# A change to a kernel

A Trainium2 kernel in raw Bass. Each change is traced through the code before it is run; then its result is given, and at the end why.

## The inputs

From the reference program:

~~~python
kernel_name = 'mk_prb_d1_jaxref_r4_e43d69'
_drawn_inputs = setup_inputs
def setup_inputs(seed: int=0):
    np.random.seed(seed)
    _w = jnp.asarray
    def _L0_attn_setup():
        import jax, jax.numpy as jnp
        import numpy as np
        import math
        D_MODEL = 256
        NUM_HEADS = 16
        D_HEAD = D_MODEL // NUM_HEADS
        N_FREQ = D_HEAD // 2 + 1
        COMPRESSION_RATIO = 0.5
        def _spectral_filter(t, mask):
            tf = jnp.fft.rfft(t, axis=-1)
            tf = tf * mask
            return jnp.fft.irfft(tf, n=t.shape[-1], axis=-1).astype(t.dtype)
        key = jax.random.key(seed)
        k_x, k_qkv, k_out, k_b, k_m = jax.random.split(key, 5)
        B, S = (2, 512)
        x = jax.random.normal(k_x, (B, S, D_MODEL), dtype=jnp.float32)
        w_qkv = jax.random.normal(k_qkv, (D_MODEL, 3 * D_MODEL), dtype=jnp.float32) / math.sqrt(D_MODEL)
        w_out = jax.random.normal(k_out, (D_MODEL, D_MODEL), dtype=jnp.float32) / math.sqrt(D_MODEL)
        b_out = jax.random.normal(k_b, (D_MODEL,), dtype=jnp.float32) * 0.01
        init_logit = math.log(COMPRESSION_RATIO / (1.0 - COMPRESSION_RATIO))
        mask_logits = init_logit + 0.1 * jax.random.normal(k_m, (N_FREQ,), dtype=jnp.float32)
        return {'x': x, 'w_qkv': w_qkv, 'w_out': w_out, 'b_out': b_out, 'mask_logits': mask_logits}
    _L0_attn_in = _L0_attn_setup()
    def _L0_ffn_setup():
        import jax, jax.numpy as jnp
        import numpy as np
        import math
        BETA = 0.9
        THRESHOLD = 1.0
        NUM_STEPS = 5
        ALPHA = 2.0
        @jax.custom_vjp
        def spike_fn(u):
            return (u > 0).astype(u.dtype)
        def _spike_fwd(u):
            return (spike_fn(u), u)
        def _spike_bwd(u, g):
            s = jnp.pi / 2.0 * ALPHA * u
            return (g * (ALPHA / 2.0) / (1.0 + s * s),)
        spike_fn.defvjp(_spike_fwd, _spike_bwd)
        key = jax.random.key(seed)
        k1, k2, k3 = jax.random.split(key, 3)
        n_embd = 256
        x = jax.random.normal(k1, (4, 512, n_embd), dtype=jnp.float32)
        W_fc = jax.random.normal(k2, (4 * n_embd, n_embd), dtype=jnp.float32) / math.sqrt(n_embd)
        W_proj = jax.random.normal(k3, (n_embd, 4 * n_embd), dtype=jnp.float32) / math.sqrt(4 * n_embd)
        return {'x': x, 'W_fc': W_fc, 'W_proj': W_proj}
    _L0_ffn_in = _L0_ffn_setup()
    _d = {'L0_attn_x': _L0_attn_in['x'], 'L0_attn_w_qkv': _L0_attn_in['w_qkv'], 'L0_attn_w_out': _L0_attn_in['w_out'], 'L0_attn_b_out': _L0_attn_in['b_out'], 'L0_attn_mask_logits': _L0_attn_in['mask_logits'], 'L0_ffn_W_fc': _L0_ffn_in['W_fc'], 'L0_ffn_W_proj': _L0_ffn_in['W_proj']}
    _x0 = _d['L0_attn_x']
    _d['L0_attn_x'] = jax.random.normal(jax.random.fold_in(jax.random.key(seed), 1), (2, 2048, 256), dtype=_x0.dtype)
    del _x0
    return _d
def setup_inputs(seed=0):
    import zlib
    import numpy as np
    out = dict(_drawn_inputs(seed))
    spreads = {}
    factors = {'L0_attn_b_out': 7.009, 'L0_attn_mask_logits': 35.705}
    for name, (base, spread) in spreads.items():
        noise = np.random.default_rng([zlib.crc32(name.encode()), seed]).standard_normal(out[name].shape)
        drawn = base * np.exp(spread * noise) if base else spread * noise
        out[name] = jnp.asarray(drawn.astype(out[name].dtype))
    for name, factor in factors.items():
        out[name] = (out[name] * factor).astype(out[name].dtype)
    return out
~~~

## The kernel

This version passes the check below. Parts that the changes do not touch are left out, as marked.

~~~python
from contextlib import ExitStack
import numpy as np
import concourse.bass as bass
from concourse import mybir
P = 128
B, S, D = 2, 2048, 256
H, DH = 16, 16
F = 4 * D
NF = DH // 2 + 1
TOK = B * S
KC = D // P
NT = TOK // P
TB = S // P
BLK = 512
NB = TOK // BLK
KT = BLK // P
QB = 2 * H * DH // P
FC = F // P
HALF = S // 2
ROWS = 4 * DH + 2
UNITS = 2 * TB
STEPS = 2 * TB
LEAD = 8
FIRST_MAX = 2 * (UNITS - LEAD)
ALONE = STEPS * (B * H - 1) + LEAD
LAG = 2
# ... lines 27 to 33 stand in the diff
SPIKES = 5
BETA = 0.9
EPS = 1e-5
SCALE = float(DH) ** -0.5
# ... lines 38 to 43 left out
def build(nc, x, wqk, wv, wout, bout, logits, wfc, wproj, basis, eye, out):
    with ExitStack() as ctx:
        def sb(name, shape, dt=F32):
            return ctx.enter_context(nc.sbuf_tensor(name, shape, dt))
        def sem(name):
            return ctx.enter_context(nc.semaphore(name))
        qk_dram = nc.dram_tensor("qk_scratch", [2, H, 2, DH, TOK], F32, kind="Internal").ap()
# ... lines 51 to 53 left out
        attnT = sb("attnT", [P, KC, TOK])
        counts = sb("counts", [P, NT, D], BF16)
        qst = [sb(f"qst{i}", [ROWS, S], F32R) for i in range(2)]
        kst = [sb(f"kst{i}", [ROWS, S], F32R) for i in range(2)]
        qup = sb("qup", [P, S], F32R)
        kup = [sb(f"kup{i}", [P, HALF], F32R) for i in range(2)]
        probs = sb("probs", [P, PS, HALF])
        vst = [sb(f"vst{i}", [P, TB, 32]) for i in range(2)]
        wfc_sb = sb("wfc_sb", [P, KC, F])
        wproj_sb = sb("wproj_sb", [P, FC, D])
        wout_sb = sb("wout_sb", [P, KC, D])
        bout_sb = sb("bout_sb", [P, D])
        ident = sb("ident", [P, P])
        relu_sb = sb("relu_sb", [P, FC, P])
        hid_sb = sb("hid_sb", [P, FC, P])
        y_sb = sb("y_sb", [P, D])
        lif = sb("lif", [P, 7, D])
        o_sb = sb("o_sb", [P, 2, TB // 2, 32])
        o_scaled = sb("o_scaled", [P, TB // 2, 32])
        o_turned = [sb(f"o_turned{i}", [P, D]) for i in range(2)]
        pmax = sb("pmax", [P, TB, 4])
# ... lines 75 to 77 left out
        rden = sb("rden", [P, TB // 2])
        stats = sb("stats", [P, KT, 6])
        meanvar = sb("meanvar", [P, KT, 2])
        rstd = sb("rstd", [P, 5, KT])
        carrier = sb("carrier", [P, 2])
        filt = sb("filt", [P, 3, NF])
# ... lines 84 to 92 stand in the diff
        wqk_raw = early[:, at:at + QB * D].rearrange("p (b d) -> p b d", b=QB)
        at += QB * D
        wqk_sb = early[:, at:at + KC * QB * P].rearrange("p (c e) -> p c e", c=KC)
        at += KC * QB * P
# ... lines 97 to 99 left out
        assert at + 2 * P <= NT * D // 2
        filter_acc = [filter_sb, early[:, at + P:at + 2 * P]]
        ends = [xnT[:, t // 4, (t % 4) * KT * D:(t % 4 + 1) * KT * D].rearrange("p (k d) -> p k d", k=KT) for t in range(NB)]
        ring = ctx.enter_context(nc.psum_tensor("ring", [P, 3, HALF], F32))
# ... lines 104 to 109 stand in the diff
            return ring[:, (4 * (g // 2) + g % 2) % 3, :]
        def unit_slot(g):
            return ring[:, (4 * (g // 2) + 2 + g % 2) % 3, :]
        mx = max_slot.rearrange("p (c e) -> p c e", c=2)
        proj_end = [ring[:, k, :].rearrange("p (k d) -> p k d", k=KT) for k in range(3)]
# ... lines 115 to 120 stand in the diff
        filt_act = sem("filt_act")
        filt_dve = sem("filt_dve")
        fold_done = sem("fold_done")
        fold_taken = sem("fold_taken")
        x_landed = [sem(f"x_landed{i}") for i in range(2)]
        ln_step = sem("ln_step")
        var_ready = sem("var_ready")
        std_ready = sem("std_ready")
        ln_done = sem("ln_done")
        tr_done = sem("tr_done")
        xb_ready = sem("xb_ready")
        xnt_copied = sem("xnt_copied")
# ... lines 133 to 141 stand in the diff
        kup_in = [sem(f"kup_in{i}") for i in range(2)]
        mx_ready = sem("mx_ready")
        mx_taken = sem("mx_taken")
        max_step = sem("max_step")
# ... lines 146 to 163 left out
        out_moved = [[sem(f"out_moved{b}_{half}") for half in range(2)] for b in range(B)]
        end_x = [sem(f"end_x{i}") for i in range(NB)]
# ... lines 166 to 170 left out
        x_blocks = x.rearrange("b (n k p) d -> (b n) p k d", k=KT, p=P)
        out_blocks = out.rearrange("b (n k p) d -> (b n) p k d", k=KT, p=P)
        def use(i, k):
            return USES * i + 2 + k
        DOWN, UP_A, UP_B = range(USES)
        def qk_psum(w):
            return banks[:, w % QK_BANKS, :]
# ... lines 178 to 192 stand in the diff
                    sp.dma_start(zero_dram[r:r + 1, c * HALF:(c + 1) * HALF],
                                 probs[0:1, 3, :]).then_inc(zero_out, 16)
            def store_block(t):
                for w in range(QB):
# ... lines 197 to 204 stand in the diff
                    for dup in range(2):
                        r = (2 * part + dup) * DH
                        sp.dma_start(qst[b][r:r + DH, :].bitcast(F32), qk_dram[0, h, part, :, tok]).then_inc(stack_in[b], 16)
                for dup in range(2):
                    r = dup * 2 * DH
                    src = qk_dram[1, h, :, :, tok].rearrange("r d t -> (r d) t")
                    sp.dma_start(kst[b][r:r + 2 * DH, :].bitcast(F32), src).then_inc(stack_in[b], 16)
            def load_upper_keys(h, b):
                for dup in range(2):
                    r = SIDE + dup * 2 * DH
                    src = qk_dram[1, h, :, :, b * S:(b + 1) * S].rearrange("r d (u c e) -> (r d) u c e", u=2, c=2)
                    sp.dma_start(kup[b][r:r + 2 * DH, :].rearrange("p (u e) -> p u e", u=2).bitcast(F32),
                                 src[:, :, 1, :]).then_inc(kup_in[b], 16)
            def load_upper_queries(h, b, half):
                cols = slice(half * HALF, (half + 1) * HALF)
                for part in range(2):
                    for dup in range(2):
                        r = SIDE + (2 * part + dup) * DH
                        src = qk_dram[0, h, part, :, b * S + half * HALF:b * S + (half + 1) * HALF]
                        sp.dma_start(qup[r:r + DH, cols].bitcast(F32), src).then_inc(qup_in[half], 16)
            def store_shift(n, b, half):
                sp.wait_ge(shift_turned, n + 1)
                cols = slice(half * HALF, (half + 1) * HALF)
                dst = qst[b][4 * DH:ROWS, cols].rearrange("r (t j q) -> r t j q", j=4, q=32)
                for j in range(4):
                    sp.dma_start(dst[:, :, j, :].bitcast(F32), shiftT[32 * j:32 * j + 16, :]).then_inc(shift_in, 16)
            def move_output(i, half):
                n, h, b = 2 * i + half, i // 2, i % 2
                sp.wait_ge(out_turned, n + 1)
                row, col = h * DH % P, b * S + half * HALF
                dst = attnT[row:row + DH, h * DH // P, col:col + HALF].rearrange("e (t j q) -> e t j q", j=4, q=32)
# ... lines 236 to 270 stand in the diff
                    sp.wait_ge(exp_done, STEPS * i + 2)
                    load_stack(h + b, 1 - b)
                    load_upper_keys(h + b, 1 - b)
                    load_upper_queries(h + b, 1 - b, 0)
                if i:
                    move_output(i - 1, 1)
                store_shift(2 * i + 1, b, 1)
                if not last:
                    sp.wait_ge(mx_ready, FIRST_MAX + STEPS * i + LEAD)
                    load_upper_queries(h + b, 1 - b, 1)
                else:
                    sp.wait_ge(misc_full, use(i - 1, UP_B) + 1)
                    for t in range(NB):
                        sp.dma_start(ends[t], x_blocks[t]).then_inc(end_x[t], 16)
                move_output(i, 0)
                if not last:
                    store_shift(2 * i + 2, 1 - b, 0)
# ... lines 288 to 293 left out
            for t in range(NB):
                sp.wait_ge(end_sum, t + 1)
                sp.dma_start(out_blocks[t], ends[t]).then_inc(end_out, 16)
            sp.wait_ge(end_out, 16 * NB)
        @block.gpsimd
        def _(pool):
            pool.memset(probs[0:1, 3, :], 0.0).then_inc(preset, 1)
            pool.wait_ge(preset, 1)
            pool.memset(lif[:, 4, :], 0.0).then_inc(preset, 1)
            for i in range(2):
                pool.wait_ge(preset, 2 + 3 * i)
                pool.memset(kst[i][4 * DH:ROWS, :].bitcast(F32), 1.0).then_inc(preset, 1)
                pool.wait_ge(preset, 3 + 3 * i)
                pool.memset(vst[i][:, :, DH:DH + 1], 1.0).then_inc(preset, 1)
                pool.wait_ge(preset, 4 + 3 * i)
                pool.memset(vst[i][:, :, DH + 1:32], 0.0).then_inc(preset, 1)
            pool.sem_inc(tr_done, 2)
            pool.sem_inc(xnt_copied, 2)
            pool.sem_inc(lo_done, QK_BANKS)
# ... lines 313 to 320 stand in the diff
            with pool.Fori(0, NB // 2) as n:
                for p in range(2):
                    t = 2 * n + p
                    pool.wait_ge(xb_ready, t + 1)
                    pool.tensor_copy(xnT[:, :, bass.ds(t * BLK, BLK)], xb[:, p]).then_inc(xnt_copied, 1)
            def stage_v(h, b, after):
                pool.wait_ge(pv_done, after)
                pool.tensor_copy(vst[b][:, :, 0:DH],
                                 v_all[:, b * TB:(b + 1) * TB, bass.ds(h * DH, DH)]).then_inc(vst_ready, 1)
            pool.wait_ge(v_taken, NB + 1)
# ... lines 331 to 333 left out
            def square(tile, part, k):
                c = slice(part * FC // 2, (part + 1) * FC // 2)
                pool.wait_ge(misc_taken, use(tile - 1, k) + 1)
                pool.tensor_tensor(hid_sb[:, c], relu_sb[:, c], relu_sb[:, c], ALU.mult).then_inc(squared, 1)
            square(0, 0, UP_A)
            def head(h, b, last=False):
# ... lines 340 to 348 left out
                for step in range(1, SPIKES):
# ... lines 350 to 352 left out
                    pool.tensor_tensor(mem, upd, spks[(step + 1) % 2], ALU.subtract).then_inc(lif_step, 1)
# ... lines 354 to 362 left out
                pool.tensor_copy(counts[:, bass.ds(i, 1), :].rearrange("p a d -> p (a d)"), acc).then_inc(lif_done, 1)
# ... lines 364 to 371 left out
        def _(act):
            act.wait_ge(logits_in, 16)
            act.activation(filt[:, 1, :], filt[:, 0, :], ACT.Exp, scale=-1.0).then_inc(filt_act, 1)
            def deviation(t):
                act.wait_ge(var_ready, t + 1)
                act.activation(rstd[:, 1, :], rstd[:, 0, :], ACT.Sqrt).then_inc(std_ready, 1)
            def take_transposed(t, p):
                act.wait_ge(tr_done, t + 1 + 2)
# ... lines 380 to 390 stand in the diff
                               ACT.Copy).then_inc(v_taken, 1)
            deviation(0)
            take_transposed(0, 0)
            act.wait_ge(fold_done, 1)
# ... lines 395 to 413 stand in the diff
                act.wait_ge(pv_done, g + 1)
                act.activation(probs[:, s % PS, :], score_slot(g), ACT.Exp, scale=SCALE).then_inc(exp_done, 1)
            def take_up(tile, part, k):
                act.wait_ge(misc_full, use(tile - 1, k) + 1)
                act.wait_ge(squared, 2 * tile + part + 1)
                act.activation(relu_sb[:, part * FC // 2:(part + 1) * FC // 2, :],
                               misc.rearrange("p (f t) -> p f t", f=FC // 2), ACT.Relu).then_inc(misc_taken, 1)
            def head(h, b, last=False):
                i = 2 * h + b
                for s in range(FIRST, STEPS + FIRST):
                    if s == 10:
                        take_up(i, 1, UP_B)
                    if s == 26:
                        act.wait_ge(misc_full, use(i, DOWN) + 1)
                        act.wait_ge(lif_done, i + 1)
                        act.activation(y_sb[:], misc[:, 0:D], ACT.Copy).then_inc(misc_taken, 1)
                    if s == 34 and not last:
                        take_up(i + 1, 0, UP_A)
# ... lines 432 to 441 stand in the diff
                for b in range(B):
                    head(h, b)
            head(H - 1, 0)
            head(H - 1, 1, last=True)
        @block.tensor
        def _(pe):
            def transpose_block(t, p):
                pe.wait_ge(ln_done, t + 1)
                for c in range(KC):
                    for k in range(KT):
                        mm = pe.transpose(even_slot[:, c * BLK + k * P:c * BLK + (k + 1) * P],
                                          x_norm[:, p, k, c * P:(c + 1) * P], ident[:])
                mm.then_inc(tr_done, 1)
            def fold_filter():
                pe.wait_ge(const_in, 48)
                pe.wait_ge(filt_dve, NF + 2)
                for w in range(QB):
                    for c in range(KC):
                        mm = pe.matmul(odd_slot[:, c * BLK + w * P:c * BLK + (w + 1) * P],
                                       wqk_raw[:, w, c * P:(c + 1) * P], filter_acc[(NF - 1) % 2],
# ... lines 462 to 469 stand in the diff
                pe.wait_ge(xb_ready, t + 1)
                for w in range(QB):
                    pe.wait_ge(lo_done, QB * t + w + 1)
                    for c in range(KC):
                        mm = pe.matmul(qk_psum(w), wqk_sb[:, c, w * P:(w + 1) * P], xb[:, p, c, :],
                                       start=(c == 0), stop=(c == KC - 1))
                        if c == KC - 1:
                            mm.then_inc(qk_ready, 1)
                        if n is not None:
                            first_max(n + 2 * w + c)
            def project_v(t, p, n=None):
                pe.wait_ge(v_taken, t + 1)
                for k in range(KT):
                    for c in range(KC):
                        mm = pe.matmul(odd_slot[:, k * D:(k + 1) * D], xb[:, p, c, k * P:(k + 1) * P], wv_sb[:, c, :],
                                       start=(c == 0), stop=(c == KC - 1))
                        if k == KT - 1 and c == KC - 1:
                            mm.then_inc(v_ready, 1)
                        if n is not None:
                            first_max(n + 2 * k + c)
            def next_transpose(t, p):
                pe.wait_ge(xb_ready, t)
                transpose_block(t, p)
            pe.wait_ge(ident_in, 16)
# ... lines 494 to 517 stand in the diff
                pe.matmul(slot[:, 0:BLK], qst[b][0:SIDE, toks], kst[b][0:SIDE, 2 * part * BLK:(2 * part + 1) * BLK],
                          start=True, stop=True)
                pe.matmul(slot[:, BLK:2 * BLK], qup[SIDE:2 * SIDE, toks], kup[b][SIDE:2 * SIDE, part * BLK:(part + 1) * BLK],
                          start=True, stop=True).then_inc(mx_ready, 1)
            def scores(g, s, b):
                half, kt = s // TB, s % TB
                for c in range(2):
                    q = half * HALF + c * BLK
                    mm = pe.matmul(score_slot(g)[:, c * BLK:(c + 1) * BLK], kst[b][:, kt * P:(kt + 1) * P],
                                   qst[b][:, q:q + BLK], start=True, stop=True)
                mm.then_inc(score_ready, 1)
            def times_v(g, s, b):
                half, kt = s // TB, s % TB
                quarters = probs[:, s % PS, :].rearrange("p (t j q) -> p j t q", j=4, q=32)
                pe.wait_ge(exp_done, g + 1 + 2)
                for j in range(4):
                    mm = pe.matmul(po[32 * j:32 * (j + 1), half * D:(half + 1) * D], vst[b][:, kt, :],
                                   quarters[:, j], start=(kt == 0), stop=(kt == TB - 1))
# ... lines 536 to 538 left out
            def pair(h, b, s, last=False, beside=lambda: None):
                i = 2 * h + b
                g = STEPS * i + s
                ahead = s < LEAD or not last
                mb = b if s < LEAD else 1 - b
# ... lines 544 to 550 stand in the diff
                    pe.wait_ge(qup_in[1], 64 * (i + 2))
                if scored:
                    if s % STEPS == 0:
                        pe.wait_ge(shift_in, 64 * (2 * i + (3 if s else 1)))
                    if s == TB:
# ... lines 556 to 563 left out
                        elif x:
                            pe.wait_ge(exp_done, x + 2)
                        scores(x, x % STEPS, sb_)
# ... lines 567 to 572 stand in the diff
                        pe.wait_ge(mx_taken, taken(g - 1))
                    maxima(g, (s - LEAD) % UNITS, mb)
                if ahead:
                    pe.wait_ge(exp_done, g + 3)
                    maxima(g + 1, (s + 1 - LEAD) % UNITS, mb)
                for v in (s - LAG, s - LAG + 1):
                    if v >= 0 and (v < STEPS or not last):
                        if v % TB == 0:
                            pe.wait_ge(po_taken, 2 * i + v // TB)
                            pe.wait_ge(vst_ready, i + 1 + v // STEPS)
                        times_v(STEPS * i + v, v % STEPS, b if v < STEPS else 1 - b)
            def up(tile, f):
                for c in range(KC):
                    mm = pe.matmul(misc[:, (f % 4) * P:(f % 4 + 1) * P], wfc_sb[:, c, f * P:(f + 1) * P],
                                   xnT[:, c, tile * P:(tile + 1) * P], start=(c == 0), stop=(c == KC - 1))
                return mm
            def down(f):
                return pe.matmul(misc[:, 0:D], hid_sb[:, f, :], wproj_sb[:, f, :],
                                 start=(f == 0), stop=(f == FC - 1))
            def head(h, b, last=False):
                i = 2 * h + b
                def beside(s):
                    if s == 6:
                        up(i, 6)
                    if s == 8:
                        up(i, 7).then_inc(misc_full, 1)
# ... lines 599 to 604 stand in the diff
                    if s == 18:
                        pe.wait_ge(squared, 2 * i + 4)
                        down(4)
# ... lines 608 to 621 left out
                        pe.wait_ge(misc_taken, use(i, UP_B))
                        up(i + 1, 4)
                    if s == 36:
# ... lines 625 to 634 stand in the diff
                    pe.wait_ge(lo_done, QB * NB + QK_BANKS)
                    up(0, 0)
                    up(0, 1)
# ... lines 638 to 645 left out
                pair(0, 0, s, beside=lambda: first_up(s))
            for h in range(H - 1):
                for b in range(B):
# ... lines 649 to 654 stand in the diff
                    pe.wait_ge(end_sum, t - 2)
                for k in range(KT):
                    tok = t * BLK + k * P
                    for c in range(KC):
                        mm = pe.matmul(proj_end[t % 3][:, k, :], attnT[:, c, tok:tok + P], wout_sb[:, c, :],
                                       start=(c == 0), stop=(c == KC - 1))
                mm.then_inc(end_proj, 1)
# ... lines 662 to 670 stand in the diff
                dve.wait_ge(ln_step, base + 1)
                dve.memset(carrier[:, 0:1], 0.0)
                for k in range(KT):
                    last = dve.bn_aggr(meanvar[:, k, :], stats[:, k, :])
# ... lines 675 to 680 stand in the diff
                dve.tensor_tensor(rstd[:, 3, :], rstd[:, 2, :], rstd[:, 2, :], ALU.mult).then_inc(ln_step, 1)
                dve.wait_ge(ln_step, base + 4)
                dve.tensor_tensor(rstd[:, 4, :], rstd[:, 3, :], rstd[:, 0, :], ALU.mult).then_inc(ln_step, 1)
                dve.wait_ge(ln_step, base + 5)
# ... lines 685 to 696 stand in the diff
                dve.wait_ge(filt_dve, 1)
                dve.reciprocal(filt[:, 0, :], filt[:, 2, :]).then_inc(filt_dve, 1)
                dve.wait_ge(filt_dve, 2)
                dve.wait_ge(const_in, 48)
                for f in range(NF):
                    to, gate = filter_acc[f % 2], filt[:, 0, f:f + 1]
                    if f == 0:
                        dve.tensor_scalar(to, basis_sb[:, f, :], gate, None, ALU.mult).then_inc(filt_dve, 1)
                    else:
                        dve.wait_ge(filt_dve, f + 2)
# ... lines 707 to 713 stand in the diff
                unit = (s - LEAD) % UNITS
                tile, first = unit // 2, 2 * (unit % 2)
# ... lines 716 to 729 stand in the diff
                    dve.tensor_reduce(nmax[:], pmax[:, half * 8:half * 8 + 8, :], AX, ALU.max,
                                      negate=True).then_inc(max_step, 1)
                if link == 1:
                    dve.wait_ge(max_step, 2 * n + 1)
                    dve.tensor_copy(shift[:, 0:8].bitcast(F32R), nmax[:]).then_inc(max_step, 1)
                if link == 2:
                    dve.wait_ge(max_step, 2 * n + 2)
                    dve.tensor_tensor(shift[:, 8:16].bitcast(F32R), nmax[:], shift[:, 0:8],
                                      ALU.subtract).then_inc(shift_split, 1)
                if link == 3:
                    dve.wait_ge(shift_split, n + 1)
                    if n:
                        dve.wait_ge(shift_in, 64 * n)
                    else:
                        dve.wait_ge(shift_blank, 1)
# ... lines 745 to 773 stand in the diff
                dve.transpose(o_sb[:, half, :, :].rearrange("p t e -> p (t e)"),
                              po[:, half * D:(half + 1) * D]).then_inc(po_taken, 1)
            def normalise_output(h, b, half):
                n = 2 * (2 * h + b) + half
                dve.wait_ge(po_taken, n + 1)
                dve.reciprocal(rden[:], o_sb[:, half, :, DH]).then_inc(den_ready, 1)
                dve.wait_ge(den_ready, n + 1)
                dve.tensor_tensor(o_scaled[:, :, 0:DH], o_sb[:, half, :, 0:DH],
                                  rden[:, :].rearrange("p (t a) -> p t a", a=1).broadcast_to([P, TB // 2, DH]),
# ... lines 783 to 790 left out
            def end_bias_of(t):
                dve.wait_ge(end_x[t], 16)
                dve.tensor_tensor(ends[t], ends[t], bout_sb[:, :].rearrange("p (k d) -> p k d", k=1).broadcast_to([P, KT, D]),
# ... lines 794 to 801 left out
            def head(h, b, last=False):
                i = 2 * h + b
                for s in range(FIRST, STEPS + FIRST):
                    g = STEPS * i + s
                    if s == TB + LAG:
# ... lines 807 to 809 left out
                    for half, start in ((1, LEAD), (0, LEAD + TB)):
                        if s == start and (half or not last):
                            for link in range(4):
                                split_shift(link, 2 * i + 2 - half, half, FIRST_MAX + g)
                    if s < LEAD or not last:
                        unit_max(g, s)
# ... lines 816 to 822 stand in the diff
                            end_base_of(t)
                    if s == STEPS + LAG + 1:
                        normalise_output(h, b, 1)
# ... lines 826 to 830 left out
            for t in range(NB):
                if t + 2 < NB:
# ... lines 833 to 836 left out
def filter_basis():
    e = np.arange(DH)
    one = np.zeros((NF, DH, DH))
    for f in range(NF):
        weight = 1.0 if f in (0, DH // 2) else 2.0
        one[f] = weight / DH * np.cos(2 * np.pi * f * (e[:, None] - e[None, :]) / DH)
    full = np.zeros((P, NF, P), np.float32)
    for g in range(P // DH):
        full[g * DH:(g + 1) * DH, :, g * DH:(g + 1) * DH] = one.transpose(1, 0, 2)
    return full
def kernel(L0_attn_x, L0_attn_w_qkv, L0_attn_w_out, L0_attn_b_out, L0_attn_mask_logits, L0_ffn_W_fc, L0_ffn_W_proj):
# ... lines 848 to 850 left out
    wqk = w_qkv[:, 0:2 * D].T.reshape(QB, P, D).transpose(1, 0, 2)
    arrays = {
# ... lines 853 to 855 left out
        "wout": np.asarray(L0_attn_w_out),
        "bout": np.asarray(L0_attn_b_out),
        "logits": np.asarray(L0_attn_mask_logits),
        "wfc": np.asarray(L0_ffn_W_fc).T,
        "wproj": np.asarray(L0_ffn_W_proj).T,
# ... lines 861 to 865 left out
    args = {
        name: nc.dram_tensor(name, a.shape, mybir.dt.from_np(a.dtype), kind="ExternalInput").ap()
# ... lines 868 to 873 left out
~~~

## The check

Each version is built for the chip and then run in the instruction-level simulator with its race detector on. The run must end, and the outputs must be finite and agree with the reference within bounds. A version can fail by a data race, a semaphore race, a deadlock, NaN or inf, wrong values, a read of memory that it has not written, or a refusal by the build. The simulator fills memory that was never written with NaN and refuses most reads of bytes that still belong to an earlier tile.

## Change 1, to the kernel above

~~~diff
--- before.py
+++ after.py
@@ -27,7 +27,7 @@
 FIRST = 6
 PS = 4
 QK_BANKS = 2
-AHEAD = [0, 4, 8, 8]
+PIECE = 6 * 16
 USES = 3
 STACK = 6 * 16
 SIDE = 4 * DH
@@ -84,9 +84,10 @@
         x_in = attnT[:, 0, 0:2 * KT * D].rearrange("p (b k d) -> p b k d", b=2, k=KT)
         x_norm = attnT[:, 0, 2 * KT * D:4 * KT * D].rearrange("p (b k d) -> p b k d", b=2, k=KT)
         xb = probs[:, 0:2, :].rearrange("p b (c t) -> p b c t", c=KC)
-        hilo = [t.rearrange("p (c t) -> p c t", c=2) for t in
-                (probs[:, 2, :], probs[:, 3, :], relu_sb[:, :, :].rearrange("p f t -> p (f t)"),
-                 hid_sb[:, :, :].rearrange("p f t -> p (f t)"))]
+        hilo = [[t.rearrange("p (c t) -> p c t", c=2) for t in
+                 (probs[:, 2, :], probs[:, 3, :], relu_sb[:, :, :].rearrange("p f t -> p (f t)"),
+                  hid_sb[:, :, :].rearrange("p f t -> p (f t)"))],
+                [attnT[:, 1, w * HALF:(w + 1) * HALF].rearrange("p (c t) -> p c t", c=2) for w in range(QB)]]
         early = counts[:, :, :].bitcast(F32).rearrange("p a b -> p (a b)")
         basis_sb = early[:, 0:NF * P].rearrange("p (f e) -> p f e", f=NF)
         at = NF * P
@@ -104,6 +105,10 @@
         banks = ctx.enter_context(nc.psum_tensor("banks", [P, 2, BLK], F32))
         po, misc = banks[:, 0, :], banks[:, 1, :]
         even_slot, max_slot, odd_slot = (ring[:, k, :] for k in range(3))
+        def first_part(n):
+            if n < 2 * TB:
+                return n % TB // 2, n // TB * 2 + n % 2
+            return n // 4, n % 4
         def score_slot(g):
             if g >= ALONE:
                 return ring[:, (2 * ALONE + g - ALONE) % 3, :]
@@ -115,6 +120,8 @@
         ident_in = sem("ident_in")
         logits_in = sem("logits_in")
         const_in = sem("const_in")
+        wfc_in = sem("wfc_in")
+        wproj_in = sem("wproj_in")
         late_in = sem("late_in")
         preset = sem("preset")
         zero_out = sem("zero_out")
@@ -133,9 +140,10 @@
         qk_ready = sem("qk_ready")
         hi_ready = sem("hi_ready")
         lo_done = sem("lo_done")
-        stored = [sem(f"stored{i}") for i in range(QB)]
+        stored = [[sem(f"stored{i}_{k}") for k in range(2)] for i in range(QB)]
         v_ready = sem("v_ready")
         v_taken = sem("v_taken")
+        first_in = [sem(f"first_in{i}") for i in range(2)]
         stack_in = [sem(f"stack_in{i}") for i in range(2)]
         blank_in = sem("blank_in")
         qup_in = [sem(f"qup_in{i}") for i in range(2)]
@@ -178,15 +186,13 @@
         block = ctx.enter_context(nc.Block())
         @block.sync
         def _(sp):
-            def load_x(t, p):
-                sp.dma_start(x_in[:, p], x_blocks[t]).then_inc(x_landed[p], 16)
-            load_x(0, 0)
+            sp.dma_start(x_in[:, 0], x_blocks[0]).then_inc(x_landed[0], 16)
             sp.dma_start(filt[:, 0, :], logits.partition_broadcast(P)).then_inc(logits_in, 16)
             sp.dma_start(ident[:], eye).then_inc(ident_in, 16)
             sp.dma_start(basis_sb, basis).then_inc(const_in, 16)
             sp.dma_start(wqk_raw, wqk).then_inc(const_in, 16)
             sp.dma_start(wv_sb, wv.rearrange("(c p) e -> p c e", p=P)).then_inc(const_in, 16)
-            load_x(1, 1)
+            sp.dma_start(x_in[:, 1], x_blocks[1]).then_inc(x_landed[1], 16)
             sp.wait_ge(preset, 1)
             for r in range(2):
                 for c in range(2):
@@ -197,8 +203,8 @@
                     g = w % 2
                     sp.wait_ge(lo_done, QB * t + w + 1 + QK_BANKS)
                     for part in range(2):
-                        dst = qk_dram[w // 2, g * 8:(g + 1) * 8, part, :, bass.ds(t * BLK, BLK)]
-                        sp.dma_start(dst, hilo[w][:, part, :]).then_inc(stored[w], 16)
+                        dst = qk_dram[w // 2, g * 8:(g + 1) * 8, part, :, t * BLK:(t + 1) * BLK]
+                        sp.dma_start(dst, hilo[t % 2][w][:, part, :]).then_inc(stored[w][t % 2], 16)
             def load_stack(h, b):
                 tok = slice(b * S, (b + 1) * S)
                 for part in range(2):
@@ -236,35 +242,39 @@
                 for j in range(4):
                     src = o_turned[half][32 * j:32 * j + DH, :].rearrange("e (t q) -> e t q", q=32)
                     sp.dma_start(dst[:, :, j, :], src).then_inc(out_moved[b][half], 16)
-            def next_x(t, p):
-                sp.wait_ge(ln_done, t + 1)
-                load_x(t + 2, p)
-            with sp.Fori(0, NB // 4) as n:
-                for p in range(2):
-                    next_x(2 * n + p, p)
-                    store_block(2 * n + p)
-            for t in range(NB // 2, NB):
-                if t < NB - 2:
-                    next_x(t, t % 2)
-                if t == NB // 2:
-                    for w in range(QB):
-                        sp.wait_ge(stored[w], 32 * (NB // 2 + 1))
+            def load_first(piece):
+                for w in range(QB):
+                    for k in range(2):
+                        sp.wait_ge(stored[w][k], 32 * (piece + 1))
+                cols = slice(piece * HALF, (piece + 1) * HALF)
+                for part in range(2):
+                    for dup in range(2):
+                        r = (2 * part + dup) * DH
+                        sp.dma_start(qst[0][r:r + DH, cols].bitcast(F32), qk_dram[0, 0, part, :, cols]).then_inc(first_in[piece], 16)
+                for dup in range(2):
+                    r = dup * 2 * DH
+                    sp.dma_start(kst[0][r:r + 2 * DH, cols].bitcast(F32),
+                                 qk_dram[1, 0, :, :, cols].rearrange("r d t -> (r d) t")).then_inc(first_in[piece], 16)
+            for t in range(NB):
+                store_block(t)
+                if t == 2:
                     sp.wait_ge(zero_out, 64)
-                    load_stack(0, 0)
                     sp.dma_start(qst[0][4 * DH:ROWS, :].bitcast(F32), zero_dram).then_inc(blank_in, 16)
+                    load_first(0)
+                if t == 4:
+                    load_first(1)
+                if t == 5:
+                    sp.dma_start(wfc_sb[:], wfc.rearrange("(c p) e -> p c e", p=P)).then_inc(wfc_in, 16)
                     load_upper_keys(0, 0)
                     load_upper_queries(0, 0, 1)
-                store_block(t)
-                if t == NB // 2:
-                    sp.dma_start(wfc_sb[:], wfc.rearrange("(c p) e -> p c e", p=P)).then_inc(late_in, 16)
-                if t == NB // 2 + 1:
-                    sp.dma_start(wproj_sb[:], wproj.rearrange("(c p) e -> p c e", p=P)).then_inc(late_in, 16)
-                if t == NB // 2 + 2:
-                    sp.dma_start(wout_sb[:], wout.rearrange("(c p) e -> p c e", p=P)).then_inc(late_in, 16)
-                    sp.dma_start(bout_sb[:], bout.partition_broadcast(P)).then_inc(late_in, 16)
-            store_shift(0, 0, 0)
+                if t == NB - 2:
+                    store_shift(0, 0, 0)
+            sp.dma_start(wproj_sb[:], wproj.rearrange("(c p) e -> p c e", p=P)).then_inc(wproj_in, 16)
+            sp.dma_start(wout_sb[:], wout.rearrange("(c p) e -> p c e", p=P)).then_inc(late_in, 16)
+            sp.dma_start(bout_sb[:], bout.partition_broadcast(P)).then_inc(late_in, 16)
             for w in range(QB):
-                sp.wait_ge(stored[w], 32 * (NB + 1))
+                for k in range(2):
+                    sp.wait_ge(stored[w][k], 32 * (NB // 2))
             def head(h, b, last=False):
                 i = 2 * h + b
                 if not last:
@@ -313,8 +323,6 @@
             pool.sem_inc(mx_taken, 2)
             pool.sem_inc(exp_done, 2)
             pool.sem_inc(pv_done, PS)
-            for w in range(QB):
-                pool.sem_inc(stored[w], 32)
             pool.sem_inc(squared, 2)
             for free in (v_taken, lif_done):
                 pool.sem_inc(free, 1)
@@ -380,11 +388,14 @@
                 act.wait_ge(xnt_copied, t + 1)
                 act.activation(xb[:, p], even_slot.rearrange("p (c e) -> p c e", c=KC),
                                ACT.Copy).then_inc(xb_ready, 1)
-            def take_high(t):
-                for w in range(QB):
-                    act.wait_ge(qk_ready, QB * t + w + 1)
-                    act.wait_ge(stored[w], 32 * (t + 1))
-                    act.activation(hilo[w][:, 0, :].bitcast(F32R), qk_psum(w), ACT.Copy).then_inc(hi_ready, 1)
+            def load_x(t):
+                act.wait_ge(ln_done, t - 1)
+                act.dma_start(x_in[:, t % 2], x_blocks[t]).then_inc(x_landed[t % 2], 16)
+            def take_high(t, w):
+                act.wait_ge(qk_ready, QB * t + w + 1)
+                if t > 1:
+                    act.wait_ge(stored[w][t % 2], 32 * (t // 2))
+                act.activation(hilo[t % 2][w][:, 0, :].bitcast(F32R), qk_psum(w), ACT.Copy).then_inc(hi_ready, 1)
             def take_v(t):
                 act.wait_ge(v_ready, t + 1)
                 act.activation(v_all[:, bass.ds(t * KT, KT), :], odd_slot.rearrange("p (k d) -> p k d", k=KT),
@@ -395,19 +406,21 @@
             act.activation(wqk_sb, odd_slot.rearrange("p (c e) -> p c e", c=KC), ACT.Copy).then_inc(fold_taken, 1)
             deviation(1)
             act.wait_ge(zero_out, 64)
-            with act.Fori(0, NB // 4) as n:
-                for p in range(2):
-                    t = 2 * n + p
-                    take_high(t)
-                    take_transposed(t + 1, 1 - p)
-                    deviation(t + 2)
-                    take_v(t)
-            for t in range(NB // 2, NB):
-                take_high(t)
+            load_x(2)
+            for t in range(NB):
+                for w in range(QB):
+                    take_high(t, w)
+                    if t == 4 and w == 1:
+                        deviation(6)
                 if t < NB - 1:
                     take_transposed(t + 1, (t + 1) % 2)
-                if t < NB - 2:
+                if t < NB - 3:
+                    load_x(t + 3)
+                if t < 4:
                     deviation(t + 2)
+                if t == 4:
+                    deviation(7)
+                    act.activation(filt[:, 1, 0:1], filt[:, 0, 0:1], ACT.Exp)
                 take_v(t)
             def exponentials(g, s):
                 act.wait_ge(score_ready, g + 1)
@@ -432,10 +445,12 @@
                     if s < STEPS or not last:
                         exponentials(STEPS * i + s, s)
             act.wait_ge(xnt_copied, NB + 2)
-            for w in range(QB):
-                act.wait_ge(stored[w], 32 * (NB + 1))
             for s in range(FIRST):
+                if s in (2, 3):
+                    act.wait_ge(stored[s - 2][0], 32 * (NB // 2))
                 if s == 4:
+                    for w in (2, 3):
+                        act.wait_ge(stored[w][0], 32 * (NB // 2))
                     take_up(0, 0, UP_A)
                 exponentials(s, s)
             for h in range(H - 1):
@@ -462,8 +477,13 @@
                                        start=True, stop=True)
                 mm.then_inc(fold_done, 1)
             def first_max(n):
-                tile, chunk, c = n // 4, n % 4, n % 2
+                (tile, chunk), c = first_part(n), n % 2
                 pe.wait_ge(mx_taken, n + 1)
+                if n == 0:
+                    pe.wait_ge(preset, 8)
+                    pe.wait_ge(blank_in, 16)
+                if n in (0, TB):
+                    pe.wait_ge(first_in[n // TB], PIECE)
                 pe.matmul(mx[:, c, :], qst[0][:, tile * P:(tile + 1) * P], kst[0][:, chunk * BLK:(chunk + 1) * BLK],
                           start=True, stop=True).then_inc(mx_ready, 1)
             def project_qk(t, p, n=None):
@@ -494,24 +514,11 @@
             transpose_block(0, 0)
             fold_filter()
             pe.wait_ge(fold_taken, 1)
-            with pe.Fori(0, NB // 4) as n:
-                for p in range(2):
-                    t = 2 * n + p
-                    project_qk(t, p)
-                    next_transpose(t + 1, 1 - p)
-                    project_v(t, p)
-            chunk = 0
-            for t in range(NB // 2, NB):
-                units = AHEAD[t - NB // 2]
-                if units and not chunk:
-                    pe.wait_ge(stack_in[0], STACK)
-                    pe.wait_ge(blank_in, 16)
-                    pe.wait_ge(preset, 8)
-                project_qk(t, t % 2, chunk if units else None)
+            for t in range(NB):
+                project_qk(t, t % 2, TB * (t - 5) if t > 4 else None)
                 if t < NB - 1:
                     next_transpose(t + 1, (t + 1) % 2)
-                project_v(t, t % 2, chunk + 2 * QB if units > QB else None)
-                chunk += 2 * units
+                project_v(t, t % 2, TB * (t - 5) + 8 if t > 4 else None)
             def maxima(g, unit, b):
                 tile, part = unit // 2, unit % 2
                 slot, toks = unit_slot(g), slice(tile * P, (tile + 1) * P)
@@ -544,7 +551,7 @@
                 sb_ = b if s < STEPS else 1 - b
                 scored = s < STEPS or not last
                 if s == LEAD and ahead:
-                    pe.wait_ge(stack_in[mb], STACK * (h + 1 + b))
+                    pe.wait_ge(stack_in[mb], STACK * (h + 1))
                     pe.wait_ge(kup_in[mb], 32 * (h + 1 + b))
                     pe.wait_ge(qup_in[0], 64 * (i + 1))
                 if s == LEAD + TB and ahead:
@@ -567,6 +574,7 @@
                 beside()
                 if ahead:
                     if g == 0:
+                        pe.wait_ge(v_taken, NB + 1)
                         pe.wait_ge(kup_in[0], 32)
                         pe.wait_ge(qup_in[1], 64)
                     else:
@@ -599,6 +607,8 @@
                     if s == 10:
                         pe.wait_ge(misc_taken, use(i, DOWN))
                         pe.wait_ge(squared, 2 * i + 3)
+                        if i == 0:
+                            pe.wait_ge(wproj_in, 16)
                         down(0)
                     if s in (12, 14, 16):
                         down((s - 10) // 2)
@@ -625,10 +635,7 @@
                         up(i + 1, 5)
                 for s in range(FIRST, STEPS + FIRST, 2):
                     pair(h, b, s, last, lambda: beside(s))
-            for n in range(chunk, 2 * (UNITS - LEAD)):
-                first_max(n)
-            pe.wait_ge(v_taken, NB + 1)
-            pe.wait_ge(late_in, 64)
+            pe.wait_ge(wfc_in, 16)
             pe.wait_ge(xnt_copied, NB + 2)
             def first_up(s):
                 if s == 0:
@@ -649,6 +656,7 @@
                     head(h, b)
             head(H - 1, 0)
             head(H - 1, 1, last=True)
+            pe.wait_ge(late_in, 32)
             for t in range(NB):
                 pe.wait_ge(out_moved[t * BLK // S][t * BLK % S // HALF], 64 * H)
                 if t >= 3:
@@ -662,9 +670,9 @@
         @block.vector
         def _(dve):
             LN_LINKS = 7
-            def normalise(t, n, p):
-                base = LN_LINKS * t
-                dve.wait_ge(x_landed[p], 16 * (n + 1))
+            def block_stats(t):
+                base, p = LN_LINKS * t, t % 2
+                dve.wait_ge(x_landed[p], 16 * (t // 2 + 1))
                 for k in range(KT):
                     last = dve.bn_stats(stats[:, k, :], x_in[:, p, k, :])
                 last.then_inc(ln_step, 1)
@@ -675,6 +683,8 @@
                 last.then_inc(ln_step, 1)
                 dve.wait_ge(ln_step, base + 2)
                 dve.tensor_scalar(rstd[:, 0, :], meanvar[:, :, 1], EPS, None, ALU.add).then_inc(var_ready, 1)
+            def block_rstd(t):
+                base = LN_LINKS * t
                 dve.wait_ge(std_ready, t + 1)
                 dve.reciprocal(rstd[:, 2, :], rstd[:, 1, :]).then_inc(ln_step, 1)
                 dve.wait_ge(ln_step, base + 3)
@@ -685,12 +695,18 @@
                 dve.tensor_scalar(rstd[:, 3, :], rstd[:, 4, :], -0.5, 1.5, ALU.mult, ALU.add).then_inc(ln_step, 1)
                 dve.wait_ge(ln_step, base + 6)
                 dve.tensor_tensor(rstd[:, 4, :], rstd[:, 3, :], rstd[:, 2, :], ALU.mult).then_inc(ln_step, 1)
-                dve.wait_ge(ln_step, base + 7)
+            def block_scale(t):
+                p = t % 2
+                dve.wait_ge(ln_step, LN_LINKS * t + 7)
                 dve.wait_ge(tr_done, t + 1)
                 for k in range(KT):
                     last = dve.tensor_scalar(x_norm[:, p, k, :], x_in[:, p, k, :], meanvar[:, k, 0:1],
                                              rstd[:, 4, k:k + 1], ALU.subtract, ALU.mult)
                 last.then_inc(ln_done, 1)
+            def normalise(t):
+                block_stats(t)
+                block_rstd(t)
+                block_scale(t)
             def build_filter():
                 dve.wait_ge(filt_act, 1)
                 dve.tensor_scalar(filt[:, 2, :], filt[:, 1, :], 1.0, None, ALU.add).then_inc(filt_dve, 1)
@@ -707,7 +723,7 @@
                         dve.scalar_tensor_tensor(out=to, in0=basis_sb[:, f, :], scalar=gate, in1=filter_acc[1 - f % 2],
                                                  op0=ALU.mult, op1=ALU.add).then_inc(filt_dve, 1)
             def first_max(n):
-                tile, chunk = n // 4, n % 4
+                tile, chunk = first_part(n)
                 dve.wait_ge(mx_ready, n + 1)
                 dve.tensor_reduce(pmax[:, tile, chunk:chunk + 1], mx[:, n % 2, :], AX, ALU.max).then_inc(mx_taken, 1)
             def unit_max(g, s):
@@ -716,14 +732,10 @@
                 dve.wait_ge(mx_ready, FIRST_MAX + g + 1)
                 dve.tensor_reduce(pmax[:, tile, first:first + 2],
                                   unit_slot(g).rearrange("p (c e) -> p c e", c=2), AX, ALU.max).then_inc(mx_taken, 1)
-            def low_parts(t, n=None):
-                for w in range(QB):
-                    if n is not None:
-                        for c in range(2):
-                            first_max(n + 2 * w + c)
-                    dve.wait_ge(hi_ready, QB * t + w + 1)
-                    dve.tensor_tensor(hilo[w][:, 1, :].bitcast(F32R), qk_psum(w), hilo[w][:, 0, :],
-                                      ALU.subtract).then_inc(lo_done, 1)
+            def low_part(t, w):
+                dve.wait_ge(hi_ready, QB * t + w + 1)
+                dve.tensor_tensor(hilo[t % 2][w][:, 1, :].bitcast(F32R), qk_psum(w), hilo[t % 2][w][:, 0, :],
+                                  ALU.subtract).then_inc(lo_done, 1)
             def split_shift(link, n, half, chunks=None):
                 if link == 0:
                     dve.wait_ge(mx_taken, chunks + 2)
@@ -745,29 +757,27 @@
                     dve.transpose(shiftT[:], shift[:]).then_inc(shift_turned, 1)
             dve.memset(o_scaled[:, :, DH:32], 0.0).then_inc(o_blank, 1)
             dve.memset(shift[:, 16:32], 0.0).then_inc(shift_blank, 1)
-            normalise(0, 0, 0)
+            normalise(0)
             build_filter()
-            normalise(1, 0, 1)
-            with dve.Fori(0, NB // 4) as n:
-                for p in range(2):
-                    t = 2 * n + p
-                    low_parts(t)
-                    normalise(t + 2, n + 1, p)
-            chunk = 0
-            for t in range(NB // 2, NB):
-                units = AHEAD[t - NB // 2]
-                low_parts(t, chunk if units else None)
-                if t < NB - 2:
-                    normalise(t + 2, t // 2 + 1, t % 2)
+            normalise(1)
+            for t in range(NB):
+                for w in range(QB):
+                    if t > 4:
+                        for n in range(2):
+                            first_max(TB * (t - 5) + 2 * w + n)
+                    low_part(t, w)
+                    if t == 4 and w < 3:
+                        (block_stats, block_rstd, block_scale)[w](6)
+                if t < 4:
+                    normalise(t + 2)
+                if t == 4:
+                    normalise(7)
                 if t == NB - 1:
                     for link in range(4):
                         split_shift(link, 0, 0, 2 * TB)
-                if units > QB:
-                    for n in range(chunk + 2 * QB, chunk + 2 * units):
-                        first_max(n)
-                chunk += 2 * units
-            for n in range(chunk, 2 * (UNITS - LEAD)):
-                first_max(n)
+                if t > 4:
+                    for n in range(8):
+                        first_max(TB * (t - 5) + 8 + n)
             def take_output(h, b, half):
                 n = 2 * (2 * h + b) + half
                 dve.wait_ge(pv_done, (n + 1) * TB + PS)
@@ -816,7 +826,7 @@
                     if s == TB + LAG + 1:
                         normalise_output(h, b, 0)
                     if last and s == TB + LAG + 1:
-                        dve.wait_ge(late_in, 64)
+                        dve.wait_ge(late_in, 32)
                         for t in range(NB):
                             end_bias_of(t)
                         for t in range(2):
~~~

### Trace

1. The hunks, in order.
- `AHEAD` goes; `PIECE = 96` arrives.
- `hilo` becomes two sets of four; set 1 lies in `attnT[:, 1, 0:4096]`.
- `first_part(n)` renumbers the first maxima over (tile, chunk).
- New semaphores: `wfc_in`, `wproj_in`, `first_in[2]`, and `stored[w][k]`.
- SP: x loads for t ≥ 2 move to the ACT queue; `load_first(piece)` replaces `load_stack(0, 0)`; weight loads and `store_shift(0, 0, 0)` move.
- Pool drops its `stored` pre-increments.
- ACT, PE and DVE loops are unrolled, with new interleaving for t = 4 to 7.
- PE: `pair`'s `stack_in` target loses `+ b`; waits on `v_taken`, `wproj_in`, `wfc_in`, `late_in` are added or moved.

2. `hilo` set 1 space. `attnT` is [128, 2, 4096]. `attnT[:, 1, w*1024:(w+1)*1024]` for w = 0..3 fills row 1 exactly. `x_in` and `x_norm` use row 0: 2·KT·D = 2048 each, so 0..4095. No overlap. Row 1's later writer is `move_output`, for h ≥ 8, and SP first waits `stored[w][k] >= 32*(NB//2)` = 128 for all w, k. That closes reuse.

3. `stored` counts. Each `store_block(t)` adds 2·16 to `stored[w][t%2]`; four blocks per parity give 128. `take_high` at t waits `32*(t//2)`: t = 2 waits 32 (block 0), t = 7 waits 96 (blocks 1, 3, 5). Block t itself cannot be stored before its own `take_high`, so the maximum then is exactly that target. Full count, no shared partial. `load_first(0)` waits 32 for both k: blocks 0 and 1. It is issued after `store_block(2)`; could block 2's partial increments make `stored[w][0] >= 32` while block 0 has not landed? Block 2's store requires `lo_done` of block 2, which follows ACT's `take_high(2, w)` with the wait of 32 on the same semaphore, so block 0 had landed. For k = 1, block 3 is not yet issued. `load_first(1)` comes after t = 4: target 64, k = 0 blocks 0, 2 with block 4 guarded likewise; k = 1 blocks 1, 3. Piece 1 covers columns 1024..2047, blocks 2 and 3. Right.

4. Is zero landing needed before `hilo[0][1]`, which is `probs[:, 3]`? ACT waits `zero_out >= 64` before its loop, so writes follow.

5. `load_x(t)` on ACT: waits `ln_done >= t-1`, so block t−2 is normalised. Order: `load_x(2)` before the loop needs ln_done 1. At iteration t it issues t+3 for t < 5: up to 7, needing ln_done ≥ t+2, block t+1. That block is already transposed, since `take_transposed(t+1)` precedes it. `x_landed[p]` target `16*(t//2+1)`: one DMA in flight per parity. Fine.

6. DVE/ACT lockstep. DVE: normalise 0, filter, normalise 1, then t = 0: low_part(0..3), normalise(2). `block_scale(2)` waits `tr_done >= 3`, with 2 pre-increments: transpose of block 0. `deviation(t+2)` on ACT at t < 4 comes after load_x and after `take_transposed(t+1)`; that needs PE `next_transpose(t+1)`, which waits `ln_done >= t+2`: done the iteration before. At t = 0: normalise(1) done. `var_ready` for t+2 needs x landed, issued earlier. No cycle.

At t = 4: ACT take_high 0, 1, deviation(6), take_high 2, 3, take_transposed(5), load_x(7) at t = 4 (4 < 5), deviation(7). DVE at t = 4: low_part(0), block_stats(6), low_part(1), block_rstd(6), needing `std_ready >= 7`. std_ready so far: deviations 0..5, so deviation(6) makes 7. ACT `take_high(4, 1)` needs qk_ready 18, PE needs lo_done for `lo_done >= 16+w+1` with 2 pre: w = 1 needs 16 real. Free. Then block_scale(6) needs `tr_done >= 7`: transpose 4, done. x for block 6 was loaded at ACT t = 3. After low_part(3), normalise(7): x loaded at ACT t = 4 after `ln_done >= 6`. `take_transposed(5)` needs block 5, normalised at DVE t = 3. block_scale(7) waits `tr_done >= 8`: transpose 5, issued by PE at t = 4. Good.

`meanvar`/`stats` reuse: block_stats(7) follows block_scale(6), with a low_part between. bn_aggr's write to `meanvar` after the read by tensor_scalar on the same engine is write-after-read, and block_stats's own wait for `ln_step >= base + 1`, raised by bn_stats after those reads, closes it; the previous chaining had the same relation. `rstd[:, 0]` rewritten by stats(6) after ACT's deviation(5) (`std_ready` waited). Good. `ln_step`: 7 increments per block: stats, aggr, then reciprocal 3, and the rest to 7. Consistent with `base + 7`.

7. ACT's added `filt[:, 1, 0:1]` Exp at t = 4 writes what the first Exp wrote and `build_filter` read via `filt_act`. Is DVE's read ordered? `fold_done` follows `filt_dve >= NF+2`, and ACT waits on it. `filt[:, 0]` was overwritten by DVE reciprocal; also covered. The value is exp of a gate, finite, and has no reader.

8. `first_part`: n in 0..31 gives tile n%16//2 (0..7), chunk n//16*2 + n%2. n 0..15: chunks 0, 1; queries and keys columns 0..1023, hence piece 0. n 16..31: chunks 2, 3, tiles 0..7, keys in piece 1. n 32..47: tile 8..11, all chunks; queries in piece 1. UNITS − LEAD = 24, 48 maxima total. TB(t−5) starts 0, 16, 32 for t = 5, 6, 7. Each t: project_qk 8 (2w+c), project_v 8 from +8. Total 48. Good.

Buffers: `mx` is `max_slot`, ring slot 1; even_slot 0, odd 2. No clash. `max_slot` bank c = n%2, wait `mx_taken >= n+1` with 2 pre: maximum n−2 taken. DVE order at t ≥ 5: maxima 2w, 2w+1 then low_part(w). PE at w: `lo_done`, matmul c0, first_max, matmul c1 with qk_ready, first_max. PE's first_max(8..15) follow next_transpose and DVE handles 8 after low_part(3): consistent. At n = 0, first_max waits `preset >= 8`, `blank_in >= 16`, and `first_in[0] >= 96`: 4+2 DMAs × 16 = 96. Matches.

9. Matmul reads `qst[0][0:128 columns]` by slice `tile*P`: which rows? The printed slice is `qst[0][:, ...]`, all 66, rows 64, 65 zeroed by `zero_dram`, and kst rows set to 1.0 by the memset under `preset`. Both written. `split_shift(.., 0, 0, 2*TB)` at t = 7 on DVE: link 0 waits `mx_taken >= 34`: 32 maxima, tiles 0..7 full, `pmax[:, 0:8, :]`. By then DVE at t = 7 has done 32 + 8 maxima. Right set.

10. `store_shift(0, 0, 0)` placed at t == NB−2 = 6 on SP, before `store_block(7)`. It waits `shift_turned >= 1`, produced by DVE's split_shift at t = 7 after low_part(7, 0..3). Does low_part(7, w) need SP's store of block 7? `take_high(7, w)` waits `stored[w][1] >= 96`: blocks 1, 3, 5, issued already. PE's `lo_done` waits do not need SP. x loads are not on SP. So no cycle: DVE finishes, SP then stores block 7. The write goes to `qst[0]` rows 64..65, columns 0..1023, while PE's first_max(32..47) read tiles 8..11, columns 1024..1535. Reads of tiles 0..7 (n < 32) ended before `mx_taken` 34. Disjoint. `blank_in` landed before n = 0.

11. Does store_block(7) being late cost anything? The `hilo` set for t = 7 is `attnT` row 1; nothing rewrites it before stored. Block 6 in set 0: `probs[:, 2:4]`, `relu_sb`, `hid_sb`. ACT exponentials s = 2, 3 wait `stored[s-2][0] >= 128`; relu and hid wait w = 2, 3 before `take_up` at s = 4. `square` on pool follows misc_taken from take_up. `probs[:, 0:2]` is `xb`: exponentials after `xnt_copied >= NB+2`; PE reads of `xb` by project_v(7) are covered by score_ready, PE order.

12. PE `pair(0,0,…)`: `up(0, 0)` into misc waits `lo_done >= 34` and `wfc_in >= 16`. kup/qup for (0,0) are issued at t = 5 on SP after load_first(1); they read blocks 0..3, which were waited for. `kup_in[0] >= 32` and `qup_in[1] >= 64` stay. Scores at s = 0 use ring slot 0 (even_slot), last read by ACT's take_transposed(7). PE project_qk(7) waits `xb_ready`, so freed. Slot 2 at g = 0 for `unit_slot(0)` is odd_slot: `v_taken >= NB+1` precedes it. What about `score_slot(1)`: (0+1)%3 = 1, max_slot, last read by first_max 47 on DVE. Its guard is in the omitted scores lines (`scored` block); the old PE waits before it on max_slot were the same tail, now with `v_taken` removed from ahead. Does scores(2) come before the v_taken wait? Slot for g = 2 is 4%3 = 1; for x ahead is not printed fully. Scores in `first_up` region use pair's `x`; at s = 0 scores 0 and 1 use slots 0, 1, so slot 2 is first touched by maxima(0). The scheme rings scores of pair 2 into slots 1 and 2, after the wait.

13. Does the moved `v_taken` wait leave another reader? `vst` staging in pool waits `v_taken >= NB+1` itself. Bank `po` was qk bank 0: `lo_done >= 34` before up; times_v comes later with LAG 2. Fine.

14. `stack_in[mb] >= STACK*(h+1)` at s = LEAD. The pair loads (h+b, 1−b). For b = 0: mb = 1, loads on stack 1 for h' = 0..h, count h+1. For b = 1: mb = 0, loads on stack 0: with load_stack(0,0) gone, heads 1..h+1: h+1 loads. Correct. `kup_in` keeps h+1+b since load_upper_keys(0, 0) remains. `qup_in[0] >= 64*(i+1)`: load_upper_queries(0,0,1) increments half 1 only; unchanged.

15. `late_in` now 32: wout and bout. DVE and PE wait 32; wproj has `wproj_in` before down(0) at i = 0, and later downs follow on PE. Pending: SP's load of `wproj` waits for nothing on its buffer, fresh memory. `bout` is waited for by DVE's end bias.

16. Legality: ACT-issued DMA is HWDGE, plain copy, no cast. ACT writes into attnT row 1 through `.bitcast(F32R)`, as for the other sets. `ends` in `xnT` untouched.

17. Race on `load_x`: ACT writes x_in[t%2] after ln_done of block t−2, the last reader (block_scale). bn_stats reads precede it through ln_step. Closed. `x_norm` rewrite waits tr_done of t−2.

18. Weighing. Every count resolves, no wait cycle appears, and new buffers are disjoint. The riskiest new access is score slots reused before `v_taken`, and `store_shift` into `qst[0]` beside first maxima; column ranges and the `g == 0` wait close them. The hidden part is the scores guard. A pass is forecast.

Verdict before the run: it passes the check (chance of passing: 77 in 100).

### Result

The version passed the check. It also gave the right result on a Trainium2 chip.

## Why change 1 passed

A near version failed with a semaphore race:

~~~text
SemaphoreRace: SP (I-148) increments semaphore 134:first_in from 96 to 112 and is not ordered after PE (I-6711)'s wait for it >= 96, which can be met by SP (I-110) (incremented it to 16), SP (I-111) (incremented it to 32), SP (I-112) (incremented it to 48), SP (I-113) (incremented it to 64), SP (I-114) (incremented it to 80), SP (I-115) (incremented it to 96) and also by SP (I-111) (incremented it to 32), SP (I-112) (incremented it to 48), SP (I-113) (incremented it to 64), SP (I-114) (incremented it to 80), SP (I-115) (incremented it to 96) and this update: on hardware the wait may pass after either.
~~~

From that version to this one:

~~~diff
--- before.py
+++ after.py
@@ -144,5 +144,5 @@
         v_ready = sem("v_ready")
         v_taken = sem("v_taken")
-        first_in = sem("first_in")
+        first_in = [sem(f"first_in{i}") for i in range(2)]
         stack_in = [sem(f"stack_in{i}") for i in range(2)]
         blank_in = sem("blank_in")
@@ -251,9 +251,9 @@
                     for dup in range(2):
                         r = (2 * part + dup) * DH
-                        sp.dma_start(qst[0][r:r + DH, cols].bitcast(F32), qk_dram[0, 0, part, :, cols]).then_inc(first_in, 16)
+                        sp.dma_start(qst[0][r:r + DH, cols].bitcast(F32), qk_dram[0, 0, part, :, cols]).then_inc(first_in[piece], 16)
                 for dup in range(2):
                     r = dup * 2 * DH
                     sp.dma_start(kst[0][r:r + 2 * DH, cols].bitcast(F32),
-                                 qk_dram[1, 0, :, :, cols].rearrange("r d t -> (r d) t")).then_inc(first_in, 16)
+                                 qk_dram[1, 0, :, :, cols].rearrange("r d t -> (r d) t")).then_inc(first_in[piece], 16)
             for t in range(NB):
                 store_block(t)
@@ -484,5 +484,5 @@
                     pe.wait_ge(blank_in, 16)
                 if n in (0, TB):
-                    pe.wait_ge(first_in, PIECE * (1 + n // TB))
+                    pe.wait_ge(first_in[n // TB], PIECE)
                 pe.matmul(mx[:, c, :], qst[0][:, tile * P:(tile + 1) * P], kst[0][:, chunk * BLK:(chunk + 1) * BLK],
                           start=True, stop=True).then_inc(mx_ready, 1)
~~~

The easiest break is the split load of the first head. `load_first(0)` and `load_first(1)` each issue 6 DMAs of 16, which is 96 = `PIECE`. PE reads piece 0 from `n == 0` and piece 1 from `n == TB`. SP issues piece 1 after `store_block(4)` and the `stored` waits, none of which waits for PE to pass its wait for piece 0.

`first_in = [sem(f"first_in{i}") for i in range(2)]`, with `pe.wait_ge(first_in[n // TB], PIECE)`, gives each piece its own semaphore. 96 is then reached only when that piece's six DMAs have all completed.

The near version used one `first_in` and waited for `PIECE * (1 + n // TB)`. The message shows the fault: SP (I-148) raises `first_in` from 96 to 112 and is not ordered after PE (I-6711)'s wait for 96. It lists I-111 to I-115 plus that update as a second way to reach 96, leaving out I-110. PE could then read `qst[0]` or `kst[0]` before I-110 has landed.

The rule comes from the message. The Trainium skill's DMA page agrees: completion on a queue is not FIFO, and each in-flight buffer wants its own semaphore.

The trace in hindsight. The forecast was right. Step 8 decided the place the near version missed: "`first_in[0] >= 96`: 4+2 DMAs × 16 = 96. Matches." The recount agrees. It counted the target without asking whether piece 1's increments could meet the same wait, so the per-piece semaphore was used but its need was not stated. Step 3 did ask that of `stored` and closed it through the wait in `take_high`.

The result settles step 10's late `store_shift(0, 0, 0)`, the `stack_in` count of step 14 and the reuse of `attnT` in step 2. Step 12 rested partly on left-out lines: the guard before `scores`, and where scores ahead fall relative to the `v_taken` wait. The run raised no fault there.

To carry over. When one DMA load is split into pieces waited for separately, check whether a later piece's increments, issued without waiting for the consumer, can fill the earlier piece's count. A matching total does not show that the right DMAs supplied it.
